# A change to a kernel

A Trainium2 kernel in raw Bass. Each change is traced through the code before it is run; then its result is given, and at the end why.

## The inputs

The reference program's inputs, by name, type and shape:

~~~text
x: float32 [32, 64, 512]
ctx_4096: float32 [32, 64, 512]
mask_BxSxS2_ff0: float32 [32, 64, 64]
g_xattn: float32 [1]
g_ffn: float32 [1]
L0_xattn_wq: float32 [512, 4096]
L0_xattn_wk: float32 [512, 1024]
L0_xattn_wv: float32 [512, 1024]
L0_xattn_wo: float32 [4096, 512]
L0_ffn_route_w: float32 [8, 512]
L0_ffn_A: float32 [8, 16, 512]
L0_ffn_Bw: float32 [8, 512, 16]
~~~

## The kernel

This version passes the check below. Parts that the changes do not touch are left out, as marked.

~~~python
from contextlib import ExitStack
import numpy as np
import concourse.bass as bass
from concourse import mybir
from concourse.alu_op_type import AluOpType as ALU
F32 = mybir.dt.float32
F32R = mybir.dt.float32r
ACT = mybir.ActivationFunctionType
AX = mybir.AxisListType
P = 128
BATCH, SEQ, DM = 32, 64, 512
HEADS, KV_HEADS, DH = 32, 8, 128
EXPERTS, RANK = 8, 16
ROPE_BASE = 10000.0
LN_EPS = 1e-5
KT = DM // P
GROUP = HEADS // KV_HEADS
HALVES, CHUNKS, SUBS = 2, 2, 2
# ... lines 19 to 21 left out
HALF_TILES = CHUNKS * CHUNK_TILES
TILES = HALVES * HALF_TILES
CHUNK_SEQS = CHUNK // SEQ
SUB_SEQS = CHUNK_SEQS // SUBS
PAIRS = SUB_SEQS // 2
HEAD_PAIRS = GROUP // 2
ER = EXPERTS * RANK
ROUTED = EXPERTS + ER
# ... lines 30 to 37 left out
TWIN_ROWS = (slice(0, SEQ), slice(SEQ, 2 * SEQ))
# ... lines 39 to 47 left out
def values_of(i):
    return [("v", i, part) for part in range(len(V_PARTS))]
BOTH_1 = [job for pair in zip(keys_of(1), values_of(1)) for job in pair]
JOBS = [*keys_of(0), *values_of(0), *BOTH_1, *values_of(2), *values_of(3), *keys_of(3), *keys_of(2)]
JOB_NO = {job: n for n, job in enumerate(JOBS)}
K_NO = {job: n for n, job in enumerate(j for j in JOBS if j[0] == "k")}
V_NO = {job: n for n, job in enumerate(j for j in JOBS if j[0] == "v")}
# ... lines 55 to 75 left out
X_PAIRS = [[("x", half, tt, c) for c in range(CHUNKS)] for half in range(HALVES) for tt in range(CHUNK_TILES)]
# ... lines 77 to 80 left out
X_NO = {pair: n for n, pair in enumerate(X_ORDER)}
X_PLACE = [0, 1, 2, 0, 3, 4, 1, 2]
# ... lines 83 to 85 left out
RING_NO = {w: n for n, w in enumerate(RING)}
FIRST_NO = {w: n for n, w in enumerate(FIRST)}
SPLIT_NO = {w: n for n, w in enumerate(w for w in FIRST + RING)}
# ... lines 89 to 93 left out
for _v in (True, False):
    LOW_NO.update({w: n for n, w in enumerate(w for w in FIRST + RING if low_on_vector(w) == _v)})
# ... lines 96 to 98 left out
PIECE_OF = {A: i for i, (first, n) in enumerate(PIECES) for A in range(first, first + n)}
HEAD_PAIRS_ALL = HEADS // 2
# ... lines 101 to 118 left out
def sums_of(k):
    early, middle, late = products_of(k)
    done = [i for b, i in early]
    after = [i for b, i in late]
    b = (early or [(0, 0)])[0][0]
    return ([(b, j) for j, s in enumerate(SUMS) if s[1] in done], [(b, j) for j, s in enumerate(SUMS) if s[1] in after])
# ... lines 125 to 152 left out
for _n, _job in enumerate(JOBS):
# ... lines 154 to 158 left out
ROPE_NO = {rope: n for n, rope in enumerate(ROPES)}
# ... lines 160 to 168 left out
def place(k, at, *piece):
    EXTRA.setdefault((k, at), []).append(piece)
for _e in range(0, HALF_TILES, 2):
    _k = 30 + _e // 2
    place(_k, 3, "turn", _e)
    place(_k, 3, "turn", _e + 1)
    place(_k, 4, "route", _e)
    place(_k, 4, "route", _e + 1)
    place(_k, 6, "turn weighted", _e)
    place(_k, 6, "turn weighted", _e + 1)
    place(_k, 7, "mix", _e)
    place(_k + 1, 1, "mix", _e + 1)
# ... lines 181 to 186 stand in the diff
NORMS += [("expert", t) for t in range(TILES)]
NORM_NO = {norm: n for n, norm in enumerate(NORMS)}
def wo_late(k):
    G, r = divmod(k, 4)
    lot = [[GROUP * G + 2, GROUP * G + 3] if G else [], [GROUP * G + 4], [], [GROUP * G + 5]][r]
    return [n for n in lot if n < HEADS] if G < KV_HEADS else []
def build(nc, x, ctx_T, mask, g_attn, g_ffn, wq, wk, wv, wo, routed_w, lora_b, table, out):
    x_tiles = x.rearrange("b s d -> (b s) d").rearrange("(t p) d -> t p d", p=P)
    out_tiles = out.rearrange("b s d -> (b s) d").rearrange("(t p) d -> t p d", p=P)
# ... lines 196 to 201 left out
    wo_kept = nc.dram_tensor("wo_kept", (HEADS, P, 2, DM), F32, kind="Internal").ap()
    with ExitStack() as stack:
# ... lines 204 to 207 left out
        def sb_at(offset, name, shape, dt=F32):
            return nc.alloc_sbuf_tensor_at(name, shape, dt, offset=offset)
        xB = sb_at(2048, "xB", [P, BLOCKS, 2, 2, CHUNK], F32R)
        near_raw = sb_at(2048, "near_raw", [P, NEAR, 512])
        base = 2048 + 57344
        wv_s = sb_at(base, "wv_s", [P, 2, KT, KV_HEADS * DH], F32R)
        ctxT = [sb_at(base + 32768 + 16384 * i, f"ctxT{i}", [P, 2, KT, CHUNK], F32R) for i in range(2)]
        wk_s = sb_at(base + 65536, "wk_s", [P, KV_HEADS, 2, KT, DH], F32R)
        vst = sb_at(base + 98304, "vst", [P, VST, 2, 512], F32R)
        kst = sb_at(base + 114688, "kst", [P, KST, CHUNK])
        wq_s = sb_at(base, "wq_s", [P, 2, BLOCKS, 2, 2, DH], F32R)
        k_r = sb_at(base + 28672, "k_r", [P, 2, CHUNK])
        acc = sb_at(base + 32768, "acc", [P, HALF_TILES, DM])
        wo_s = [sb_at(base + place, f"wo_s{i}", [P, 2, DM], F32R)
                for i, place in enumerate((49152, 53248, 57344, 61440, 86016, 114688))]
        v_s = sb_at(base + 65536, "v_s", [P, 2, 2, CHUNK_TILES, DH], F32R)
        p_high = sb_at(base + 73728, "p_high", [P, 2, 512], F32R)
        o_s = sb_at(base + 77824, "o_s", [P, 2, PAIRS, GROUP, P], F32R)
        q_r = [sb_at(base + place, f"q_r{i}", [P, CHUNK_SEQS, 2, SEQ])
               for i, place in enumerate((98304, 102400, 106496, 110592, 94208, 118784))]
        wq_raw = sb_at(base + 122880, "wq_raw", [P, 2, KT, 2 * DH])
        x_third = sb_at(base + 131072, "x_third", [P, 2, DM])
        p_low = sb_at(base + 131072, "p_low", [P, PAIRS, 2, GROUP * SEQ], F32R)
        copies = sb_at(base + 135168, "copies", [P, 3, CHUNK])
        rot_third = sb_at(base + 90112, "rot_third", [P, CHUNK])
        prob_even = sb_at(base + 141312, "prob_even", [P, 512])
        prob_odd = sb_at(base + 92160, "prob_odd", [P, 512])
# ... lines 235 to 241 stand in the diff
            offset = cursor[0]
            cursor[0] += (4 * int(np.prod(shape[1:])) + 31) // 32 * 32
            return sb_at(offset, name, shape, dt)
        x_near = sb_at(cursor[0], "x_near", [P, 2 * CHUNKS, 512])
        raw = sb("raw", [P, RAW, 512])
        v_both = sb("v_both", [P, 2, CHUNK_TILES, DH], F32R)
        combined = sb("combined", [P, 4, 2, P])
# ... lines 249 to 252 left out
        lora_bT = sb("lora_bT", [P, DM])
        gates = sb("gates", [P, 2])
        gates_t = sb("gates_t", [P, 2])
# ... lines 256 to 266 left out
        small, score, turned = bank("small"), bank("score"), bank("turned")
        attn = [bank("attn0"), bank("attn1")]
        kv_banks = [score, turned] + attn
# ... lines 270 to 285 left out
        stored = [sem(f"stored{t}") for t in range(HALF_TILES)]
        made, x_turned, produced, scored = sem("made"), sem("x_turned"), sem("produced"), sem("scored")
        probs_turned, values_used, out_projected = sem("probs_turned"), sem("values_used"), sem("out_projected")
        x1_turned, routed, weighted_turned, mixed = sem("x1_turned"), sem("routed"), sem("weighted_turned"), sem("mixed")
# ... lines 290 to 300 left out
        weighted, out_ready = sem("weighted"), sem("out_ready")
        mix_scaled, out_ready_g = sem("mix_scaled"), sem("out_ready_g")
# ... lines 303 to 312 left out
        def x_place(w):
            turn = X_PLACE[x_number(w)]
            if turn < 2:
                return x_near[:, CHUNKS * turn + w[3], :]
            return x_third[:, w[3], :] if turn == 2 else far_raw[0][:, CHUNKS * (turn - 3) + w[3], :]
# ... lines 318 to 337 left out
        def raw_halves(w):
            here = raw_place(w)
            if w[0] == "ctx":
                return ctxT[w[1] % 2][:, 0, w[2], :], ctxT[w[1] % 2][:, 1, w[2], :], here
            if w[0] == "wk":
                return *(wk_s[:, w[1], part] for part in range(2)), here.rearrange("p (k n) -> p k n", k=KT)
            if w[0] == "wv":
                return *(wv_s[:, part, w[1], w[2] * 512:(w[2] + 1) * 512] for part in range(2)), here
            return wo_s[w[1] % WO_SLOTS][:, 0], wo_s[w[1] % WO_SLOTS][:, 1], here
        def wq_halves(b, piece):
            first, blocks = PIECES[piece]
            here = wq_s[:, b % 2, first:first + blocks]
            if piece == 0:
                src = wq_raw[:, b % 2, :, 0:DH].rearrange("p (b k) n -> p b k n", b=2)
            elif piece == 1:
                src = wq_raw[:, b % 2, 2:4, DH:2 * DH].unsqueeze(1)
            else:
                src = combined[:, first - S2:first - S2 + 2]
            return here[:, :, 0], here[:, :, 1], src
# ... lines 357 to 368 left out
        def expert_banks(t):
            if t >= HALF_TILES:
                work = ((small, proj[2]), (turned, attn[1]), (small, proj[2]), (score, attn[0]))[(t - HALF_TILES) // 2]
                return proj[t % 2], work[t % 2]
            return (turned, score)[t % 2], (small, score)[t % 2]
# ... lines 374 to 382 left out
        def x_split(pair):
            tt = pair % CHUNK_TILES
            cols = slice(tt * P, (tt + 1) * P)
            c0, c1 = (x_place(w) for w in X_PAIRS[pair])
            for first, n, src in ((B11, 2, c0[:, :].rearrange("p (b k t) -> p b k t", b=2, k=2)),
                                  (T1, 2, combined[:, 0:2]), (T3, 2, combined[:, 2:4]),
                                  (B22, 1, c1[:, 2 * P:].rearrange("p (b k t) -> p b k t", b=1, k=2))):
                yield src, [xB[:, first:first + n, part, :, cols] for part in range(2)]
        block = stack.enter_context(nc.Block())
        @block.sync
        def _(e):
# ... lines 394 to 400 left out
            def fetch_x(no):
                if X_BEFORE[no] is not None:
                    e.wait_ge(x_low, 4 * X_BEFORE[no] + 4)
                elif X_PLACE[no] >= 3:
# ... lines 405 to 416 left out
            def store_job(job):
# ... lines 418 to 422 left out
                else:
# ... lines 424 to 426 left out
                    for part in range(2):
                        e.dma_start(v_kept[i, ch, part, :, tt, :], vst[:, n % VST, part, :].bitcast(F32)).then_inc(
# ... lines 429 to 434 left out
            def fetch_acc(half, t):
                e.dma_start(acc[:, t, :], x_tiles[half * HALF_TILES + t]).then_inc(acc_in[t], 16)
            def fetch_wq(b):
                e.wait_ge(produced, BLOCKS * (b - 1))
                kept = b - HEAD_PAIRS_ALL
                before = min(b - 2, HEAD_PAIRS_ALL - 2 + b % 2)
                e.wait_ge(wq_stored[b % 2], 16 * (max(kept, before) // 2 + 1))
                e.dma_start(wq_s[:, b % 2].rearrange("p a h k n -> p (a h k n)").bitcast(F32),
                            wq_kept[kept].rearrange("p a h k n -> p (a h k n)")).then_inc(wq_in[b % 2], 16)
            def fetch_keys(u):
# ... lines 445 to 451 left out
                elif g == 0:
# ... lines 453 to 455 left out
            def fetch_values(u):
# ... lines 457 to 465 left out
                cols = slice(g % 4 * DH, g % 4 * DH + DH)
                for twin in range(2):
                    for part in range(2):
                        rows = TWIN_ROWS[twin if part == 0 else 1 - twin]
                        e.dma_start(v_s[rows, u % 2, twin, :, :].bitcast(F32),
                                    v_kept[index, g // 4, part, TWIN_ROWS[twin], :, cols]).then_inc(v_in[u % 2], 16)
                e.dma_start(v_both[:, u % 2, :, :].bitcast(F32), v_kept[index, g // 4, 0, :, :, cols]).then_inc(v_in[u % 2], 16)
# ... lines 473 to 478 left out
                m = n % HEADS
                e.wait_ge(wo_stored[m % WO_SLOTS], 16 * (m // WO_SLOTS + 1))
                if n - WO_SLOTS < HEADS:
                    e.wait_ge(wo_stored[n % WO_SLOTS], 16 * ((n - WO_SLOTS) // WO_SLOTS + 1))
                e.dma_start(wo_s[n % WO_SLOTS][:, :, :].bitcast(F32), wo_kept[m]).then_inc(wo_in[n % WO_SLOTS], 16)
            def store(n):
# ... lines 485 to 495 stand in the diff
            def fetch_first(w):
                e.dma_start(raw_place(w).rearrange("p (k n) -> p k n", k=KT) if w[0] == "wk" else raw_place(w),
                            raw_source(w)).then_inc(first_in[FIRST_NO[w]], 16)
            def store_xB(B):
                e.wait_ge(x_low, 4 * CHUNK_TILES)
                e.dma_start(xB_kept[B].rearrange("p h k n -> p (h k n)"),
# ... lines 502 to 514 left out
            for n, job in enumerate(JOBS):
# ... lines 516 to 523 left out
                if n == 12:
                    for c in range(CHUNKS):
                        fetch_mask(c)
                    for i, g in enumerate((g_attn, g_ffn)):
                        e.dma_start(gates[:, i:i + 1], g.rearrange("(a n) -> a n", a=1).to_broadcast([P, 1])).then_inc(
                            gates_in, 16)
                if n == 14:
                    e.dma_start(routedT[:, :, :], routed_w).then_inc(routed_in, 16)
                    e.dma_start(lora_bT[:, :], lora_b).then_inc(routed_in, 16)
# ... lines 533 to 584 left out
                    for n in range(max(GROUP * G + 2, HEADS), min(GROUP * G + 6, GROUP * GROUPS)):
                        fetch_wo(n)
                if k in (30, 32):
                    fetch_mask(CHUNKS + (k - 30) // 2)
                for t in range(HALF_TILES):
                    if 30 + t // 2 == k - 1:
                        store(t)
# ... lines 592 to 598 stand in the diff
            def free(b):
                if b.name in drained:
                    e.wait_ge(*drained[b.name])
            def turn(b, at, src, rows=P, cols=1):
                for i in range(cols):
                    last = e.transpose(b[:, at + i * rows:at + (i + 1) * rows], src[:, i * P:(i + 1) * P], ident[0:rows, 0:rows])
                return last
            def make(n):
                kind, i, which = JOBS[n]
                b = kv_banks[n % 4]
                if n >= 4:
                    before = JOBS[n - 4]
                    if before[0] == "k":
                        e.wait_ge(rope_added, ROPE_NO[before] + 1)
                    else:
                        e.wait_ge(v_low, V_NO[before] + 1)
# ... lines 615 to 619 left out
                for kt in range(KT):
# ... lines 621 to 625 left out
                    for m, (s, mv) in enumerate(SPLIT_PRODUCTS):
# ... lines 627 to 632 left out
            def turn_x(pair):
                e.wait_ge(ln_done, NORM_NO[X_PAIRS[pair][1]] + 1)
                for c, w in enumerate(X_PAIRS[pair]):
                    if X_NO[pair]:
                        e.wait_ge(x_copied, 2 * X_NO[pair] - 1 + c)
                    turn(proj[c], 0, x_place(w), cols=KT).then_inc(x_turned, 1)
            def product(b, i):
# ... lines 640 to 644 left out
                elif i == 1 and b:
                    e.wait_ge(q_summed, 4 * b - 2)
                elif i == 2:
                    e.wait_ge(copied, 3 * b + 1)
                elif i == 3:
                    e.wait_ge(copied, 3 * b + 2)
                elif i == 4:
                    e.wait_ge(q_summed, 4 * b + 1)
                elif i == 5 and b:
                    e.wait_ge(q_summed, 4 * b)
                elif i == 6:
# ... lines 656 to 664 left out
                for kt in range(2):
                    for m, (s, mv) in enumerate(SPLIT_PRODUCTS):
                        last = e.matmul(dst[:, :], wq_s[:, b % 2, A, s, kt, :], xB[:, B, mv, kt, :],
                                        start=(first and kt == 0 and m == 0), stop=(kt == 1 and m == 2), skip_group_check=True)
# ... lines 669 to 685 left out
            def turn_probs(k):
                e.wait_ge(normalised, k + 1)
                free(turned)
                for bp in range(PAIRS):
                    for hp in range(HEAD_PAIRS):
                        src = (hp * PAIRS + bp) * P
                        dst = (bp * HEAD_PAIRS + hp) * P
                        last = e.transpose(turned[:, dst:dst + P], prob_of(k)[:, src:src + P], ident)
                last.then_inc(probs_turned, 1)
                drained[turned.name] = probs_low, 2 * k + 2
            def times_values(k):
                u, s = divmod(k, SUBS)
                tiles = [s * PAIRS + bp for bp in range(PAIRS)]
# ... lines 699 to 702 left out
                cols = [slice(bp * GROUP * SEQ, (bp + 1) * GROUP * SEQ) for bp in range(PAIRS)]
                for bp in range(PAIRS):
# ... lines 705 to 709 left out
                    elif k:
                        e.wait_ge(x1_added, 2 * k - 1 + bp)
                    b = out_bank(k, bp)
                    for twin in range(2):
                        e.matmul(b[:, cols[twin]], v_s[:, u % 2, twin, tiles[bp], :], p_high[:, twin, cols[bp]],
                                 start=(twin == 0), stop=False, skip_group_check=True)
                    e.matmul(b[:, :], v_both[:, u % 2, tiles[bp], :], p_low[:, bp].rearrange("p t n -> p (t n)"),
                             start=False, stop=True, skip_group_check=True).then_inc(values_used, 1)
            def project_out(k, bp):
                G = k // (CHUNKS * SUBS)
                e.wait_ge(out_low, 2 * k + bp + 1)
                for h in range(GROUP):
# ... lines 722 to 726 left out
                    for i, (s, m) in enumerate(SPLIT_PRODUCTS):
# ... lines 728 to 730 left out
            def expert(what, t):
                at, par = expert_place(t), t % 2
                b_turn, b_work = expert_banks(t)
                if what == "turn":
                    e.wait_ge(ln_done, NORM_NO["expert", t] + 1)
                    if t < HALF_TILES:
                        if par:
                            e.wait_ge(masked, 30 + t // 2 + 1)
                        free(b_turn)
                    elif t < HALF_TILES + 2:
                        e.wait_ge(q_summed, 4 * Q_BLOCKS)
                    else:
                        e.wait_ge(x1_copied, t - 1)
                    turn(b_turn, 0, at, cols=KT).then_inc(x1_turned, 1)
                    drained[b_turn.name] = x1_copied, t + 1
                elif what == "route":
                    e.wait_ge(x1_copied, t + 1)
                    if t == 0:
                        e.wait_ge(routed_in, 32)
                    elif t >= TILES - 2:
                        e.wait_ge(x1_added, 2 * STEPS - TILES + t + 1)
                    elif t >= HALF_TILES + 4:
                        e.wait_ge(mix_scaled, t - HALF_TILES - 3)
                    elif t >= HALF_TILES + 2:
                        e.wait_ge(probs_low, 2 * STEPS)
                        e.wait_ge(x1_added, 2 * (STEPS - 1))
                    elif t >= HALF_TILES:
                        e.wait_ge(out_ready, HALF_TILES)
                    elif par == 0:
                        e.wait_ge(out_ready, t)
                    for i in range(KT):
                        last = e.matmul(b_work[:, 0:ROUTED], at[:, i * P:(i + 1) * P], routedT[:, i, :],
                                        start=(i == 0), stop=(i == KT - 1))
                    last.then_inc(routed, 1)
                elif what == "turn weighted":
                    e.wait_ge(weighted, t + 1)
                    turn(b_work, 0, at[:, 0:ER]).then_inc(weighted_turned, 1)
                    if par and t < HALF_TILES:
                        drained[score.name] = weighted_copied, t + 1
                else:
                    b = small if t < HALF_TILES else b_work
# ... lines 772 to 778 stand in the diff
            def between(k, at):
                for what, i in EXTRA.get((k, at), ()):
                    expert(what, i)
            for n in range(len(JOBS)):
                make(n)
                if n == X_TURN:
# ... lines 785 to 792 left out
            drained[turned.name] = rope_added, ROPE_NO[JOBS[-3]] + 1
# ... lines 794 to 834 left out
            turn_probs(k + 1)
            project_out(k, 0)
            project_out(k, 1)
            times_values(k + 1)
            scores(k + 3)
            turn_probs(k + 2)
# ... lines 841 to 849 stand in the diff
            times_values(k + 3)
            experts("turn", k + 1)
            experts("mix", k)
            experts("route", k + 1)
            project_out(k + 3, 0)
            experts("turn weighted", k + 1)
            experts("turn", k + 2)
# ... lines 857 to 876 stand in the diff
            def norm_begin(norm, src):
                n = NORM_NO[norm]
                i = n % 4
                if n >= 4:
                    e.wait_ge(ln_done, n - 3)
                e.bn_stats(stats[:, i, :], src).then_inc(ln_stats, 1)
# ... lines 883 to 885 left out
                e.tensor_scalar(var_eps[:, i:i + 1], moments[:, i, 1:2], LN_EPS, None, ALU.add).then_inc(ln_var, 1)
            def norm_end(norm, dst, src):
# ... lines 888 to 890 left out
                e.tensor_scalar(dst, src, moments[:, i, 0:1], rstd[:, i:i + 1], ALU.subtract, ALU.mult).then_inc(ln_done, 1)
# ... lines 892 to 898 left out
            def x_lows(pair):
                for i, (src, (high, low)) in enumerate(x_split(pair)):
                    e.wait_ge(x_high, 4 * X_NO[pair] + i + 1)
                    e.tensor_tensor(low, src, high.bitcast(F32), ALU.subtract).then_inc(x_low, 1)
            def raw_low(w):
                if low_on_vector(w):
                    high, low, here = raw_halves(w)
                    e.wait_ge(raw_high, SPLIT_NO[w] + 1)
                    e.tensor_tensor(low, here, high.bitcast(F32), ALU.subtract).then_inc(raw_low_v, 1)
            def by_cos(r, dst, src):
                cos = tab[:, COS:COS + SEQ].unsqueeze(1).to_broadcast([P, CHUNK_SEQS, SEQ])
                e.wait_ge(shifted, r + 1)
                e.tensor_tensor(dst, src, cos, ALU.mult).then_inc(times_cos, 1)
            def rope_add(r, dst, src):
                e.wait_ge(times_sin, r + 1)
                e.wait_ge(times_cos, r + 1)
                e.tensor_tensor(dst, src, by_seq(rotated(r)), ALU.add).then_inc(rope_added, 1)
            def finish_job(n):
# ... lines 917 to 921 left out
                else:
                    v = V_NO[job]
                    high, low = (vst[:, v % VST, part, :] for part in range(2))
# ... lines 925 to 933 left out
            def q_sum(b, j):
# ... lines 935 to 939 left out
                elif b == 0 and j == 0:
                    for slot in range(VST):
                        e.wait_ge(v_stored[slot], 32 * len(range(slot, len(V_NO), VST)))
                elif b == HEAD_PAIRS and j == 2:
                    for slot in range(KST):
                        e.wait_ge(k_stored[slot], 16 * K_JOBS // KST)
                elif b == HEAD_PAIRS and j == 0:
# ... lines 947 to 949 left out
                e.tensor_tensor(q_tile(b, j), by_seq(copies[:, copy, :]), by_seq(proj[PRODUCTS[i][2]][:, :]),
                                ALU.add).then_inc(q_summed, 1)
            def q_cos(b, j):
                by_cos(ROPE_NO["q", b, j], q_tile(b, j), q_tile(b, j))
            def q_add(b, j):
                rope_add(ROPE_NO["q", b, j], q_tile(b, j), q_tile(b, j))
            def by_row(k):
                return prob_of(k)[:, :].rearrange("p (r k) -> p r k", r=ROWS)
            def mask_scores(k):
# ... lines 959 to 967 left out
                e.scalar_tensor_tensor(out=by_head, in0=score[:, :].rearrange("p (h n) -> p h n", h=HEAD_PAIRS),
                                       scalar=SCALE, in1=m, op0=ALU.mult, op1=ALU.add).then_inc(masked, 1)
                e.wait_ge(masked, k + 1)
                e.tensor_reduce(neg_max[:, k % 2, :], by_row(k), AX.X, ALU.max, negate=True).then_inc(max_found, 1)
            def sum_rows(k):
                e.wait_ge(exponentials, k + 1)
                e.tensor_reduce(row_sum[:, k % 2, :], by_row(k), AX.X, ALU.add).then_inc(summed, 1)
                e.wait_ge(summed, k + 1)
                e.reciprocal(row_inv[:, k % 2, :], row_sum[:, k % 2, :]).then_inc(inverted, 1)
            def prob_low(k, *twins):
                for twin in twins:
                    rows = TWIN_ROWS[twin]
                    e.wait_ge(probs_high, 2 * k + twin + 1)
                    if k:
                        e.wait_ge(values_used, PAIRS * k)
                    else:
                        e.wait_ge(zeros_set, 1)
                    e.tensor_tensor(p_low[rows, :, twin, :], turned[rows, :].rearrange("p (b n) -> p b n", b=PAIRS),
                                    p_high[rows, twin, :].bitcast(F32).rearrange("p (b n) -> p b n", b=PAIRS),
                                    ALU.subtract).then_inc(probs_low, 1)
            def attn_low(k, bp):
                src = out_bank(k, bp)[:, :].rearrange("p (t h q) -> p h t q", t=2, h=GROUP)
                high, low = (o_s[:, part, bp, :, :].rearrange("p h (t q) -> p h t q", t=2) for part in (0, 1))
                e.wait_ge(out_high, 2 * k + bp + 1)
                e.tensor_tensor(low, src, high.bitcast(F32), ALU.subtract).then_inc(out_low, 1)
            def add_out(k, bp):
                u, sub = divmod(k, SUBS)
                G, c, index = chunk_of(u)
                tile = c * CHUNK_TILES + sub * PAIRS + bp
                e.wait_ge(out_projected, GROUP * (2 * k + bp + 1))
                if k < 4:
                    e.wait_ge(gates_ready, 1)
                e.wait_ge(acc_in[tile], 16 * (G // KV_HEADS + 1))
                if G % KV_HEADS:
                    e.wait_ge(x1_added, 2 * (k - CHUNKS * SUBS) + bp + 1)
                e.scalar_tensor_tensor(out=acc[:, tile, :], in0=out_bank(k, bp)[:, :], scalar=gates_t[:, 0:1], in1=acc[:, tile, :],
                                       op0=ALU.mult, op1=ALU.add).then_inc(x1_added, 1)
            def expert_norms_begin(tiles):
                for t in tiles:
                    last = HALF_STEPS - 4 + HALF_STEPS * (t // HALF_TILES) + t % HALF_TILES // 2
                    e.wait_ge(x1_added, 2 * last + t % 2 + 1)
                    norm_begin(("expert", t), acc[:, t % HALF_TILES, :])
            def expert_norms_end(tiles):
                for t in tiles:
                    if t >= HALF_TILES + 4:
                        e.wait_ge(produced, BLOCKS * Q_BLOCKS)
                    elif t >= 2 and t < HALF_TILES + 2:
                        e.wait_ge(mixed, t - 1)
                    norm_end(("expert", t), expert_place(t), acc[:, t % HALF_TILES, :])
            def expert(what, t):
                at, par = expert_place(t), t % 2
                best, rank, ranks, weight = (top[:, par, p:q] for p, q in (
                    (0, 1), (1, 2), (2, 2 + EXPERTS), (2 + EXPERTS, 2 + 2 * EXPERTS)))
                b = expert_banks(t)[1]
                logits = b[:, 0:EXPERTS]
                if what == "route":
                    e.wait_ge(routed, t + 1)
                    e.tensor_reduce(best, logits, AX.X, ALU.max).then_inc(top_found, 1)
                    e.wait_ge(top_found, t + 1)
                    e.scalar_tensor_tensor(out=ranks, in0=logits, scalar=best, in1=tab[:, RANKS:RANKS + EXPERTS],
                                           op0=ALU.is_equal, op1=ALU.mult).then_inc(top_ranked, 1)
                    e.wait_ge(top_ranked, t + 1)
                    e.tensor_reduce(rank, ranks, AX.X, ALU.max).then_inc(rank_found, 1)
                    e.wait_ge(rank_found, t + 1)
                    e.scalar_tensor_tensor(out=weight, in0=ranks, scalar=rank, in1=best.to_broadcast([P, EXPERTS]),
                                           op0=ALU.is_equal, op1=ALU.mult).then_inc(weight_set, 1)
                    e.wait_ge(weight_set, t + 1)
                    by_expert = "p (e r) -> p e r"
                    e.tensor_tensor(at[:, 0:ER].rearrange(by_expert, e=EXPERTS),
# ... lines 1037 to 1046 stand in the diff
            for w in FIRST[:BEFORE_JOBS] + SPLITS_BESIDE[0]:
                raw_low(w)
            for n in range(len(JOBS)):
                if n in X_BESIDE:
                    x_norms_begin(X_BESIDE[n])
                for q in SUMS_BESIDE.get(n, ()):
                    q_sum(*q)
                if n > KEYS_3_MADE:
                    finish_key(n - 1)
                if n > SCORES_AFTER:
                    sum_rows(0)
# ... lines 1058 to 1076 left out
            def experts(what, k):
                for t in tiles_of(k):
                    expert(what, t)
            def ropes_left(k):
                for q in ropes_of(k)[1] + ropes_of(k)[2]:
                    q_cos(*q)
                    q_add(*q)
            for k in range(WIDE):
                early, late = sums_of(k)
                ropes = ropes_of(k)
                if k:
                    mask_scores(k)
                    expert_norms_end(norms_of(k - 1))
# ... lines 1090 to 1093 left out
                if k:
# ... lines 1095 to 1097 left out
                    sum_rows(k)
# ... lines 1099 to 1110 left out
                if k:
                    add_out(k - 1, 0)
                between(k, 3)
                for q in ropes[0]:
                    q_cos(*q)
                between(k, 4)
                if k % 4 != 3:
                    prob_low(k, 0)
                for q in ropes[0]:
                    q_add(*q)
                prob_low(k, *((0, 1) if k % 4 == 3 else (1,)))
                between(k, 5)
                if k:
                    add_out(k - 1, 1)
                between(k, 6)
                between(k, 7)
                between(k, 8)
# ... lines 1128 to 1154 stand in the diff
            attn_low(k + 1, 1)
            mask_scores(k + 3)
            expert_norms_end(tiles_of(k))
            prob_low(k + 2, 0, 1)
# ... lines 1159 to 1167 stand in the diff
            add_out(k + 2, 0)
            expert_norms_end(tiles_of(k + 1))
            add_out(k + 2, 1)
            attn_low(k + 3, 0)
            attn_low(k + 3, 1)
            expert_norms_begin(tiles_of(k + 2))
            experts("route", k + 1)
            expert_norms_end(tiles_of(k + 2))
            (b0, b1), (c0, c1) = tiles_of(k + 2), tiles_of(k + 3)
            add_out(k + 3, 0)
            expert_norms_begin([c0])
# ... lines 1179 to 1189 stand in the diff
        def _(e):
            def x_copies(pair):
                for c, w in enumerate(X_PAIRS[pair]):
                    e.wait_ge(x_turned, 2 * X_NO[pair] + c + 1)
                    e.activation(x_place(w), proj[c][:, :], ACT.Copy).then_inc(x_copied, 1)
            def x_highs(pair):
                e.wait_ge(x_copied, 2 * X_NO[pair] + 2)
                for i, (src, (high, low)) in enumerate(x_split(pair)):
# ... lines 1198 to 1202 left out
                    elif X_NO[pair] == CHUNK_TILES:
                        for B in range(BLOCKS)[2 * i:2 * i + 2]:
                            e.wait_ge(xB_moved[B], 16)
                    e.activation(high, src, ACT.Copy).then_inc(x_high, 1)
            def raw_split(w):
                high, low, here = raw_halves(w)
# ... lines 1209 to 1211 left out
                if w[0] == "wo":
# ... lines 1213 to 1215 left out
                    elif n < WO_SLOTS:
# ... lines 1217 to 1224 left out
                e.activation(high, here, ACT.Copy).then_inc(raw_high, 1)
            def wq_split(b, piece):
                high, low, src = wq_halves(b, piece)
# ... lines 1228 to 1235 left out
                e.activation(high, src, ACT.Copy).then_inc(wq_high, 1)
            def shift(r, src):
# ... lines 1238 to 1242 left out
                elif ROT_BEFORE[r] is not None:
                    e.wait_ge(rope_added, ROT_BEFORE[r] + 1)
                dst = by_seq(rotated(r))
                e.activation(dst[0:half], src[half:DH], ACT.Copy)
                e.activation(dst[half:DH], src[0:half], ACT.Copy).then_inc(shifted, 1)
# ... lines 1248 to 1272 left out
            def prob_high(k):
# ... lines 1274 to 1276 left out
                for twin, rows in enumerate(TWIN_ROWS):
                    e.activation(p_high[TWIN_ROWS[1 - twin], twin, :], turned[rows, :], ACT.Copy)
                    e.activation(p_high[rows, twin, :], turned[rows, :], ACT.Copy).then_inc(probs_high, 1)
            def attn_high(k, bp):
# ... lines 1281 to 1283 left out
                src = out_bank(k, bp)[:, :].rearrange("p (t h q) -> p h t q", t=2, h=GROUP)
                high = o_s[:, 0, bp, :, :].rearrange("p h (t q) -> p h t q", t=2)
                e.activation(high, src, ACT.Copy).then_inc(out_high, 1)
            def expert(what, t):
                at = expert_place(t)
                b_turn, b_work = expert_banks(t)
                if what == "turn":
                    e.wait_ge(x1_turned, t + 1)
                    e.activation(at, b_turn[:, :], ACT.Copy).then_inc(x1_copied, 1)
# ... lines 1293 to 1299 stand in the diff
                for what, i in EXTRA.get((k, at), ()):
                    expert(what, i)
            for w in FIRST[:BEFORE_JOBS]:
                raw_split(w)
            for n in range(len(JOBS)):
                for w in SPLITS_BESIDE.get(n, ()) if n < KEYS_3_MADE else ():
# ... lines 1306 to 1308 left out
                if n == 20:
                    e.wait_ge(gates_in, 32)
                    e.activation(gates_t[:, :], gates[:, :], ACT.Tanh).then_inc(gates_ready, 1)
# ... lines 1312 to 1326 left out
            def experts(what, k):
                for t in tiles_of(k):
                    expert(what, t)
# ... lines 1330 to 1384 left out
            experts("turn", k)
# ... lines 1386 to 1388 left out
            experts("turn weighted", k)
            attn_high(k + 3, 0)
            attn_high(k + 3, 1)
            experts("turn", k + 1)
            experts("scale", k)
            experts("turn weighted", k + 1)
            experts("turn", k + 2)
# ... lines 1396 to 1408 stand in the diff
            norms_done = [0]
            def inverse_std(norm):
                n = NORM_NO[norm]
                i = n % 4
                e.wait_ge(ln_var, n + 1)
                if n >= 4:
                    e.wait_ge(ln_done, n - 3)
                e.tensor_tensor(rstd[:, i:i + 1], var_eps[:, i:i + 1], power[:, :], ALU.pow).then_inc(ln_rstd, 1)
            def raw_low(w):
                if not low_on_vector(w):
                    high, low, here = raw_halves(w)
                    e.wait_ge(raw_high, SPLIT_NO[w] + 1)
                    e.tensor_tensor(low, here, high.bitcast(F32), ALU.subtract).then_inc(raw_low_g, 1)
            def combine_weights(b, parts=(0, 1)):
# ... lines 1423 to 1425 left out
                if 0 in parts:
# ... lines 1427 to 1431 left out
                    e.tensor_tensor(s1, a21, a22, ALU.add).then_inc(wq_combined, 1)
# ... lines 1433 to 1438 left out
            def weight_low(b, piece):
                high, low, src = wq_halves(b, piece)
                e.wait_ge(wq_high, 4 * b + piece + 1)
                e.tensor_tensor(low, src, high.bitcast(F32), ALU.subtract).then_inc(wq_low, 1)
            def combine_x(pair):
                c0, c1 = (x_place(w) for w in X_PAIRS[pair])
                left, right = slice(0, 2 * P), slice(2 * P, 4 * P)
# ... lines 1446 to 1450 left out
                e.tensor_tensor(t1, c1[:, left], c0[:, left], ALU.subtract).then_inc(x_combined, 1)
                e.tensor_tensor(t3, c1[:, right], c1[:, left], ALU.subtract).then_inc(x_combined, 1)
                e.wait_ge(x_combined, 4 * no + 1)
                e.tensor_tensor(t2, c1[:, right], t1, ALU.subtract).then_inc(x_combined, 1)
                e.wait_ge(x_combined, 4 * no + 3)
                e.tensor_tensor(t4, c0[:, right], t2, ALU.subtract).then_inc(x_combined, 1)
# ... lines 1457 to 1459 left out
            def by_sin(r):
# ... lines 1461 to 1463 left out
                e.tensor_tensor(r3, r3, sin, ALU.mult).then_inc(times_sin, 1)
            def by_row(k):
                return prob_of(k)[:, :].rearrange("p (r k) -> p r k", r=ROWS)
            def subtract_max(k):
                e.wait_ge(max_found, k + 1)
                e.tensor_tensor(by_row(k), by_row(k), neg_max[:, k % 2, :].unsqueeze(2).to_broadcast([P, ROWS, SEQ]),
                                ALU.add).then_inc(less_max, 1)
            def normalise(k):
                e.wait_ge(inverted, k + 1)
                e.tensor_tensor(by_row(k), by_row(k), row_inv[:, k % 2, :].unsqueeze(2).to_broadcast([P, ROWS, SEQ]),
                                ALU.mult).then_inc(normalised, 1)
# ... lines 1475 to 1503 left out
            for k in range(WIDE):
                ropes = ropes_of(k)
                pieces = weights_of(k)
                if k:
# ... lines 1508 to 1510 left out
                    elif k % 4 == 1:
                        for n in wo_late(k - 1):
                            raw_low(("wo", n))
                    elif pieces:
# ... lines 1515 to 1535 left out
                        by_sin(ROPE_NO["q", *q])
                    for q in ropes[2]:
                        by_sin(ROPE_NO["q", *q])
                for n in wo_late(k) if k % 4 else ():
                    raw_low(("wo", n))
                for t in norms_of(k):
                    inverse_std(("expert", t))
# ... lines 1543 to 1550 stand in the diff
            k = WIDE
            subtract_max(k)
            normalise(k)
            by_sin(ROPE_NO["q", Q_BLOCKS - 1, 3])
            subtract_max(k + 1)
            normalise(k + 1)
            subtract_max(k + 2)
            normalise(k + 2)
            expert_norms(k)
            subtract_max(k + 3)
# ... lines 1561 to 1571 stand in the diff
    angle = np.arange(SEQ, dtype=np.float32)[None, :] * inv_freq.astype(np.float32)[:, None]
    table = np.zeros((P, TABLE), np.float32)
    table[:, COS:COS + SEQ] = np.concatenate([np.cos(angle), np.cos(angle)])
    table[:, SIN:SIN + SEQ] = np.concatenate([-np.sin(angle), np.sin(angle)])
    table[:, IDENT:IDENT + P] = np.eye(P, dtype=np.float32)
    table[:, RANKS:] = np.arange(EXPERTS, 0, -1, dtype=np.float32)
    return table
def kernel(**inputs):
# ... lines 1580 to 1582 left out
    laid = {
        "in_x": given["x"],
        "in_ctx_T": given["ctx_4096"].reshape(BATCH * SEQ, DM).T,
# ... lines 1586 to 1592 left out
        "in_routed_w": np.concatenate([given["L0_ffn_route_w"], given["L0_ffn_A"].reshape(ER, DM)]).T.reshape(
            KT, P, ROUTED).transpose(1, 0, 2),
        "in_lora_b": given["L0_ffn_Bw"].transpose(0, 2, 1).reshape(ER, DM),
# ... lines 1596 to 1602 left out
    args.append(nc.dram_tensor("out", (BATCH, SEQ, DM), F32, kind="ExternalOutput").ap())
# ... lines 1604 to 1606 left out
~~~

## The check

Each version is built for the chip and then run in the instruction-level simulator with its race detector on. The run must end, and the outputs must be finite and agree with the reference within bounds. A version can fail by a data race, a semaphore race, a deadlock, NaN or inf, wrong values, a read of memory that it has not written, or a refusal by the build. The simulator fills memory that was never written with NaN and refuses most reads of bytes that still belong to an earlier tile.

## Change 1, to the kernel above

~~~diff
--- before.py
+++ after.py
@@ -181,6 +181,7 @@
 def tiles_of(k):
     t = HALF_TILES + 2 * (k - WIDE)
     return t, t + 1
+LAST_PARTS = (slice(0, DM // 2), slice(DM // 2, DM))
 def norms_of(k):
     return [t for t in range(HALF_TILES) if 29 + t // 2 == k]
 NORMS = [x for n in sorted(X_BESIDE) for x in X_PAIRS[X_BESIDE[n]]]
@@ -235,7 +236,7 @@
         late_s = sb_at(base + 122880, "late_s", [P, 2, DM])
         expert_s = sb_at(base + 126976, "expert_s", [P, 2, DM])
         last_s = sb_at(2048, "last_s", [P, 4, DM])
-        mix_s = sb_at(2048 + 16384, "mix_s", [P, 6, DM])
+        mix_s = sb_at(2048 + 16384, "mix_s", [P, 5, DM])
         far_raw = [sb_at(base + place, f"far_raw{i}", [P, KT, 512]) for i, place in enumerate((135168, 122880))]
         cursor = [base + 143360]
         def sb(name, shape, dt=F32):
@@ -485,11 +486,16 @@
                 half, t = divmod(n, HALF_TILES)
                 if n < HALF_TILES:
                     e.wait_ge(out_ready, n + 1)
-                elif n < TILES - 2:
+                elif n < TILES - 3:
                     e.wait_ge(out_ready_g, n - HALF_TILES + 1)
+                elif n < TILES - 1:
+                    e.wait_ge(out_ready, n + 1 - (HALF_TILES - 3))
+                if n < TILES - 1:
+                    e.dma_start(out_tiles[n], acc[:, t, :]).then_inc(stored[t], 16)
                 else:
-                    e.wait_ge(out_ready, n + 1 - (HALF_TILES - 2))
-                e.dma_start(out_tiles[n], acc[:, t, :]).then_inc(stored[t], 16)
+                    for i, cols in enumerate(LAST_PARTS):
+                        e.wait_ge(out_ready, HALF_TILES + 3 + i)
+                        e.dma_start(out_tiles[n][:, cols], acc[:, t, cols]).then_inc(stored[t], 16)
                 if half + 1 < HALVES:
                     e.wait_ge(stored[t], 16)
                     fetch_acc(half + 1, t)
@@ -592,7 +598,7 @@
             for t in range(HALF_TILES, TILES):
                 store(t)
             for t in range(HALF_TILES):
-                e.wait_ge(stored[t], 32)
+                e.wait_ge(stored[t], 32 if t + 1 < HALF_TILES else 48)
         @block.tensor
         def _(e):
             drained = {}
@@ -772,7 +778,12 @@
                     e.wait_ge(weighted_copied, t + 1)
                     if par and t < HALF_TILES:
                         e.wait_ge(out_ready, t)
-                    e.matmul(b[:, :], at[:, ER:ER + P], lora_bT[:, :], start=True, stop=True).then_inc(mixed, 1)
+                    if t + 1 < TILES:
+                        e.matmul(b[:, :], at[:, ER:ER + P], lora_bT[:, :], start=True, stop=True).then_inc(mixed, 1)
+                    else:
+                        e.wait_ge(mix_scaled, 3)
+                        for b_part, cols in zip((turned, b), LAST_PARTS):
+                            e.matmul(b_part[:, cols], at[:, ER:ER + P], lora_bT[:, cols], start=True, stop=True).then_inc(mixed, 1)
             def experts(what, k):
                 for t in tiles_of(k):
                     expert(what, t)
@@ -841,9 +852,10 @@
             project_out(k + 1, 0)
             experts("turn", k)
             project_out(k + 1, 1)
-            experts("route", k)
+            expert("route", tiles_of(k)[0])
             times_values(k + 2)
             turn_probs(k + 3)
+            expert("route", tiles_of(k)[1])
             project_out(k + 2, 0)
             experts("turn weighted", k)
             project_out(k + 2, 1)
@@ -857,20 +869,20 @@
             project_out(k + 3, 1)
             (a0, a1), (b0, b1), (c0, c1) = (tiles_of(last) for last in range(k + 1, STEPS))
             expert("mix", a0)
+            expert("turn", c0)
             expert("route", b0)
-            expert("turn", c0)
-            expert("mix", a1)
             expert("route", b1)
             expert("turn", c1)
+            expert("route", c0)
+            expert("route", c1)
             expert("turn weighted", b0)
-            expert("route", c0)
             expert("turn weighted", b1)
-            expert("route", c1)
+            expert("mix", a1)
             expert("mix", b0)
             expert("turn weighted", c0)
             expert("mix", b1)
+            expert("turn weighted", c1)
             expert("mix", c0)
-            expert("turn weighted", c1)
             expert("mix", c1)
         @block.vector
         def _(e):
@@ -1037,10 +1049,16 @@
                                     b[:, EXPERTS:ROUTED].rearrange(by_expert, e=EXPERTS),
                                     weight.unsqueeze(2).to_broadcast([P, EXPERTS, RANK]), ALU.mult).then_inc(weighted, 1)
                 elif what == "mix":
-                    here = acc[:, t % HALF_TILES, :]
-                    e.wait_ge(mixed, t + 1)
-                    e.scalar_tensor_tensor(out=here, in0=(small if t < HALF_TILES else b)[:, :], scalar=gates_t[:, 1:2], in1=here, op0=ALU.mult,
-                                           op1=ALU.add).then_inc(out_ready, 1)
+                    here, src = acc[:, t % HALF_TILES, :], small if t < HALF_TILES else b
+                    if t + 1 < TILES:
+                        e.wait_ge(mixed, t + 1)
+                        e.scalar_tensor_tensor(out=here, in0=src[:, :], scalar=gates_t[:, 1:2], in1=here, op0=ALU.mult,
+                                               op1=ALU.add).then_inc(out_ready, 1)
+                    else:
+                        for i, (part, cols) in enumerate(zip((turned, src), LAST_PARTS)):
+                            e.wait_ge(mixed, TILES + i)
+                            e.scalar_tensor_tensor(out=here[:, cols], in0=part[:, cols], scalar=gates_t[:, 1:2],
+                                                   in1=here[:, cols], op0=ALU.mult, op1=ALU.add).then_inc(out_ready, 1)
             def between(k, at):
                 for what, i in EXTRA.get((k, at), ()):
                     expert(what, i)
@@ -1128,27 +1146,26 @@
                 expert_norms_begin(norms_of(k))
             k, q = WIDE, (Q_BLOCKS - 1, 3)
             before = ropes_of(k - 1)[1][0]
+            q_cos(*before)
+            q_add(*before)
             mask_scores(k)
             attn_low(k - 1, 0)
             attn_low(k - 1, 1)
             q_sum(*q)
             sum_rows(k)
             mask_scores(k + 1)
-            q_cos(*before)
-            q_add(*before)
             q_cos(*q)
+            q_add(*q)
+            prob_low(k, 0, 1)
             add_out(k - 1, 0)
-            prob_low(k, 0)
-            q_add(*q)
-            prob_low(k, 1)
+            sum_rows(k + 1)
             add_out(k - 1, 1)
-            sum_rows(k + 1)
             attn_low(k, 0)
             attn_low(k, 1)
             mask_scores(k + 2)
             prob_low(k + 1, 0, 1)
+            add_out(k, 0)
             sum_rows(k + 2)
-            add_out(k, 0)
             add_out(k, 1)
             expert_norms_begin(tiles_of(k))
             attn_low(k + 1, 0)
@@ -1159,9 +1176,10 @@
             sum_rows(k + 3)
             add_out(k + 1, 0)
             add_out(k + 1, 1)
-            experts("route", k)
+            expert("route", tiles_of(k)[0])
             attn_low(k + 2, 0)
             attn_low(k + 2, 1)
+            expert("route", tiles_of(k)[1])
             expert_norms_begin(tiles_of(k + 1)[:1])
             prob_low(k + 3, 0, 1)
             expert_norms_begin(tiles_of(k + 1)[1:])
@@ -1179,11 +1197,12 @@
             expert_norms_end([c0])
             add_out(k + 3, 1)
             expert_norms_begin([c1])
+            expert_norms_end([c1])
             expert("route", b0)
-            expert_norms_end([c1])
             expert("route", b1)
             expert("route", c0)
             expert("route", c1)
+            expert("mix", b1)
             expert("mix", c0)
             expert("mix", c1)
         @block.scalar
@@ -1293,7 +1312,7 @@
                 elif what == "turn weighted":
                     e.wait_ge(weighted_turned, t + 1)
                     e.activation(at[:, ER:ER + P], b_work[:, 0:P], ACT.Copy).then_inc(weighted_copied, 1)
-                elif what == "scale" and t < TILES - 2:
+                elif what == "scale":
                     e.wait_ge(mixed, t + 1)
                     e.activation(mix_s[:, t - HALF_TILES, :], b_work[:, :], ACT.Copy, scale=gates_t[:, 1:2]).then_inc(mix_scaled, 1)
             def between(k, at):
@@ -1396,13 +1415,12 @@
             (a0, a1), (b0, b1), (c0, c1) = (tiles_of(last) for last in range(k + 1, STEPS))
             expert("scale", a0)
             expert("turn", c0)
-            expert("scale", a1)
             expert("turn", c1)
             expert("turn weighted", b0)
             expert("turn weighted", b1)
+            expert("scale", a1)
+            expert("turn weighted", c0)
             expert("scale", b0)
-            expert("turn weighted", c0)
-            expert("scale", b1)
             expert("turn weighted", c1)
         @block.gpsimd
         def _(e):
@@ -1543,8 +1561,8 @@
             def expert_norms(k):
                 for t in tiles_of(k):
                     inverse_std(("expert", t))
-            def add_mixes(k):
-                for t in tiles_of(k):
+            def add_mixes(tiles):
+                for t in tiles:
                     here = acc[:, t % HALF_TILES, :]
                     e.wait_ge(mix_scaled, t - HALF_TILES + 1)
                     e.tensor_tensor(here, here, mix_s[:, t - HALF_TILES, :], ALU.add).then_inc(out_ready_g, 1)
@@ -1561,11 +1579,11 @@
             normalise(k + 3)
             expert_norms(k + 1)
             expert_norms(k + 2)
-            add_mixes(k)
+            add_mixes(tiles_of(k))
             expert_norms(k + 3)
             e.wait_ge(ln_done, len(NORMS))
-            add_mixes(k + 1)
-            add_mixes(k + 2)
+            add_mixes(tiles_of(k + 1))
+            add_mixes(tiles_of(k + 2)[:1])
 def constants():
     half = DH // 2
     inv_freq = np.float32(1.0) / np.float32(ROPE_BASE) ** (np.arange(0, DH, 2, dtype=np.float32) / np.float32(DH))
~~~

### Trace

1. Hunks in order.
 - `LAST_PARTS`: two 256-column halves.
 - `mix_s` goes from 6 to 5 slots.
 - `store`: new thresholds for n = 13, 14; n = 15 becomes two DMAs on `stored[7]`, whose final wait becomes 48.
 - Tensor `mix` of the last tile: two matmuls, into `turned` and `b`, each incrementing `mixed`, after `mix_scaled` >= 3.
 - Tensor: route of step k is split around `times_values(k + 2)` and `turn_probs(k + 3)`; the tail is reordered.
 - Vector `mix`: the last tile in two halves. The ropes, `prob_low`, `add_out` and `sum_rows` around WIDE are reordered, route is split, `norms_end([c1])` moves before route b0, and mix b1 is added.
 - Scalar: `scale` loses its guard; a1 moves later and b1 goes.
 - GpSimd: `add_mixes` takes tiles and does five in all.

2. Numbers. `X_PLACE` has 8 entries for 2 halves, so CHUNK_TILES = 4, HALF_TILES = 8 and TILES = 16. With `t = HALF_TILES + 2 * (k - WIDE)`, step k has tiles 8, 9; a = 10, 11; b = 12, 13; c = 14, 15. Work banks by `expert_banks`: 8 small, 9 proj2, 10 turned, 11 attn1, 12 small, 13 proj2, 14 score, 15 attn0. Turn banks are proj0 and proj1.

3. Does every mix have exactly one finisher? Scalar scales 8, 9, 10, 11, 12, so `mix_scaled` ends at 5 and the slots are `t - HALF_TILES` = 0 to 4, inside `[P, 5, DM]`. GpSimd adds 8, 9, then 10, 11, then `tiles_of(k + 2)[:1]` = 12; `out_ready_g` ends at 5. Vector mixes 13, 14, 15. No tile is missed or doubled in the printed calls.

4. Store thresholds. n = 8..12 wait `out_ready_g` 1..5. Vector's `out_ready` is 8 after the first half, then 9 (tile 13), 10 (tile 14), 11 and 12 (halves of 15). n = 13 waits 13 + 1 - 5 = 9, n = 14 waits 10, and n = 15 waits 11 then 12. These agree. The second half's vector write touches columns 256 to 511 while the first DMA reads 0 to 255, so they are disjoint. `stored[7]` receives 16 + 16 + 16 = 48, the full total, so no partial count from two DMAs is relied on.

5. Are `mixed` counts in tile order? Tensor issues mix a0, a1, b0, b1, c0, c1: 11, 12, 13, 14, 15, then 16 and 17. Scalar waits 11 (a0), 12 (a1), 13 (b0). Vector waits 14, 15, then `TILES + i` = 16, 17. Each count is met by one engine's in-order increments.

6. Is `turned` free for the first half of tile 15? Its last occupant is tile 10: route, transpose, mix, then scalar's `scale` read. That scale is the third increment, and `e.wait_ge(mix_scaled, 3)` covers it. The other half uses attn0, whose transpose was copied out (`weighted_copied` >= 16). Vector reads `turned` while Tensor may write attn0: different banks, so the collision that the Trainium skill's PSUM page describes does not arise. Each half begins with `start=True` in its own bank, so neither clears the other's bits. Vector reads each half from the same pair, `(turned, src)` with src = attn0.

7. Other banks in the new tail. Turn c0 before route b0 uses proj0: `x1_copied` >= 13 means tile 12 was copied out. Turn c1 uses proj1 with `x1_copied` >= 14. Route b0/b1 wait `mix_scaled` 1 and 2, freeing small and proj2 from tiles 8 and 9. Route c0 and c1, now before the weighted turns of b, wait `x1_added` 2·STEPS - 1 and 2·STEPS; every score read and `add_out` that precedes on Vector is then complete. `out_bank` itself is left out, but these thresholds are unaltered.

8. Can the tail cycle?
 - Tensor: mix a0, turn c0, route b0, b1, turn c1, route c0, c1, weighted b0, b1, mix a1, b0, weighted c0, mix b1, weighted c1, mix c0, c1.
 - Scalar: scale a0, turn c0, c1, weighted b0, b1, scale a1, weighted c0, scale b0, weighted c1.
 - Vector: norm c0, `add_out(k + 3, 1)`, norm c1, route b0, b1, c0, c1, mix b1, c0, c1.

 Turn c1 needs `ln_done` of 15, which needs GpSimd's `expert_norms(k + 3)`, which sits after `add_mixes` of 8, 9, and those two additions need only early scales. Weighted b0 needs Vector's route b0, already issued by Tensor. Scale a1 needs mix a1, which needs only old `weighted_copied` 12. Mix b0 needs weighted b0's copy; scalar scale b0 comes after weighted c0, and Tensor's weighted c0 after mix b0. Mix c1 needs the early scale a0. Everything runs through.

9. Split route of 8, 9. Vector: route 8, `attn_low(k + 2, ...)`, route 9. Tensor: route 8, `times_values(k + 2)`, `turn_probs(k + 3)`, route 9, `project_out(k + 2, 0)`. `times_values(k + 2)` needs `add_out(k + 1, ...)`, earlier on Vector; `turn_probs(k + 3)` needs `sum_rows(k + 3)`, also earlier. `prob_low(k + 3)` comes after route 9 and after its turn. `project_out(k + 2, 0)` needs `attn_low(k + 2, 0)`, which precedes Vector's wait for route 9. No cycle.

10. Could moving `q_cos(*before)` ahead of `mask_scores(k)` block? It needs `shifted`, and `q_add` needs `times_sin`. GpSimd issues the by_sin calls of step WIDE - 1 before `subtract_max(k)`, so `before` never needed this mask on that path. Scalar's exponentials of step k lie behind `subtract_max(k)`; if they stood before the shift, the earlier order would have stopped on the same by_sin. The order of rope counts stays before, then q.

11. `q_add(q)` and `prob_low(k, 0, 1)` now precede `add_out(k - 1, 0)`. by_sin of q follows `normalise(k)`, fed by `sum_rows(k)` earlier on Vector. `prob_low(k)` needs `turn_probs(k)` and `values_used` 2k; `times_values(k - 1)` waits at most `x1_added` 2k - 2, already made. Only `times_values(k)` needs the delayed additions.

12. Suspicion: `sum_rows(k + 1)` now stands before `add_out(k - 1, 1)`, and `times_values(k)` second half waits `x1_added` 2k. If scalar issued `attn_high(k, 1)` before the exponentials of k + 1, this would stop. Those scalar lines are left out. The removed order one step later had `sum_rows(k + 2)` before `add_out(k, 0)`, so scalar places the exponentials of k + 2 ahead of `attn_high(k + 1, 1)`; the same spacing at k + 1 makes this sound, though unseen. Moving `add_out(k, 0)` ahead of `sum_rows(k + 2)` needs only `project_out(k, 0)`, behind `turn_probs(k + 1)`, whose inputs are ready.

13. `acc` accesses: GpSimd adds 10 to 12 after `ln_done` of all norms; Vector's 13 follows its own norm read. `top` parity scratch keeps its vector order.

14. Forecast: no printed line yields a failure. The riskiest new access is the write to `turned` by the last mix, closed by `e.wait_ge(mix_scaled, 3)`. The residual risk is the unseen scalar order in step 12. The version should pass.

Verdict before the run: it passes the check (chance of passing: 84 in 100).

### Result

The version passed the check. It also gave the right result on a Trainium2 chip.

## Why change 1 passed

A near version failed with a data race:

~~~text
PsumBankConflict: PSUM bank conflict (core 0): DVE READ(attn0) and the earlier PE WRITE(attn0) both use PSUM bank 6, partitions 0-31, and nothing orders them: the earlier instruction is PE instruction #5025 and engine DVE is only synchronized with PE instructions through #5024.
Prior Instruction I-8288 :  PE Matmult out=[dt.float32@attn0_set+256:[[512, 128], [1, 256]]] in=[dt.float32@lora_bT_96_set+256:[[512, 128], [1, 256]], dt.float32@last_s_84_set+1664:[[2048, 128], [1, 128]]] start_tensor_calc=True stop_tensor_calc=True tile_size=(128, 128) tile_position=(0, 0)  update:S[mixed]++1
[cut]
~~~

From that version to this one:

~~~diff
--- before.py
+++ after.py
@@ -782,7 +782,7 @@
                         e.matmul(b[:, :], at[:, ER:ER + P], lora_bT[:, :], start=True, stop=True).then_inc(mixed, 1)
                     else:
-                        for cols in LAST_PARTS:
-                            e.matmul(b[:, cols], at[:, ER:ER + P], lora_bT[:, cols], start=True, stop=True,
-                                     skip_group_check=True).then_inc(mixed, 1)
+                        e.wait_ge(mix_scaled, 3)
+                        for b_part, cols in zip((turned, b), LAST_PARTS):
+                            e.matmul(b_part[:, cols], at[:, ER:ER + P], lora_bT[:, cols], start=True, stop=True).then_inc(mixed, 1)
             def experts(what, k):
                 for t in tiles_of(k):
@@ -1056,7 +1056,7 @@
                                                op1=ALU.add).then_inc(out_ready, 1)
                     else:
-                        for i, cols in enumerate(LAST_PARTS):
+                        for i, (part, cols) in enumerate(zip((turned, src), LAST_PARTS)):
                             e.wait_ge(mixed, TILES + i)
-                            e.scalar_tensor_tensor(out=here[:, cols], in0=src[:, cols], scalar=gates_t[:, 1:2],
+                            e.scalar_tensor_tensor(out=here[:, cols], in0=part[:, cols], scalar=gates_t[:, 1:2],
                                                    in1=here[:, cols], op0=ALU.mult, op1=ALU.add).then_inc(out_ready, 1)
             def between(k, at):
~~~

The riskiest place is the last tile's mix, now two matmuls so that Vector can add one half, and the sync queue store it, without waiting for the other. By the Trainium skill's PSUM page, two engines must not access one bank and quadrant at once, even at disjoint columns.

The near version put both halves in attn0. Vector, after `e.wait_ge(mixed, TILES + i)` with i = 0, was ordered only after the first half's matmul. The message says this: DVE is synchronized through PE instruction #5024, while #5025 (I-8288) writes `attn0_set+256`. Waiting for the first half's columns did not order a read of the same bank against the second matmul.

Here `zip((turned, b), LAST_PARTS)` sends the first half to `turned`, and Vector's `zip((turned, src), LAST_PARTS)` reads it there. The second half stays in attn0, read only after `mixed` >= 17.

`turned` must also be free. Its last user is tile 10, whose product Scalar reads in `scale`; that is the third `mix_scaled` increment (tiles 8, 9, 10), so `e.wait_ge(mix_scaled, 3)` orders the write after it. Dropping that wait was not run.

The trace in hindsight. Step 6 decided it: it tested both the separate banks and the earlier occupant of `turned`. The recounts of `mixed`, `out_ready`, `out_ready_g` and `stored[7]` (17, 12, 5, 48) hold.

Step 12: "needs only `project_out(k, 0)`" is false. `add_out` also waits on `acc_in[tile]` and, where `G % KV_HEADS` is nonzero, on `x1_added`; neither count waits on the moved `sum_rows(k + 2)`. Step 11's "Only `times_values(k)` needs the delayed additions" is false too: where `G % KV_HEADS` is nonzero, `add_out(k + 3, bp)` waits `x1_added` 2k - 1 + bp, but it comes later on Vector itself, so this adds no cycle.

Steps 10 and 12 rested on left-out rope and Scalar lines, and step 7 on the unseen `out_bank`. The simulator pass settles that its run meets no deadlock or race there; the chip run shows a right result in that run.

To carry over. When one PSUM result is split so that a reader starts on the first part while TensorE writes the second, check that the parts lie in different banks or in different quadrants, and that a wait covers the last reader of any bank borrowed for it.
